# A change to a kernel

A Trainium2 kernel in raw Bass. Each change is traced through the code before it is run; then its result is given, and at the end why.

## The inputs

The reference program's inputs, by name, type and shape:

~~~text
x: float32 [2, 1024, 2048]
ctx_4096: float32 [2, 2048, 2048]
g_xattn: float32 [1]
g_ffn: float32 [1]
L0_xattn_x1_scale: float32 [1]
L0_xattn_x1_zp: float32 [1]
L0_xattn_x2_scale: float32 [1]
L0_xattn_x2_zp: float32 [1]
L0_ffn_U: float32 [2048, 512]
L0_ffn_S: float32 [512]
L0_ffn_V: float32 [2048, 512]
~~~

## The kernel

This version passes the check below. Parts that the changes do not touch are left out, as marked.

~~~python
import concourse.bass as bass
from concourse import mybir
from contextlib import ExitStack
def gated_block_program(nc, x, ctx_in, g_xattn, g_ffn, s1, z1, s2, z2, U, S, V, out):
    f32, bf16, f16, i32 = mybir.dt.float32, mybir.dt.bfloat16, mybir.dt.float16, mybir.dt.int32
    ALU, ACT, AX = mybir.AluOpType, mybir.ActivationFunctionType, mybir.AxisListType
    P = 128
    NB, SEQ, D = x.shape
    RANK = V.shape[1]
    KT = D // P
    RT = RANK // P
    W = 512
    NQ = D // W
    TB = SEQ // P
    NT = NB * TB
    CK = 2
    CQ = KT // CK
    CB = NQ * CQ
    NST = 4
    EPS = 1e-5
    MAGIC = 1.5 * 2.0 ** 23
    XS = 2.0 ** 9
    WS = 2.0 ** 14
    HS = 2.0 ** -15
# ... lines 25 to 27 left out
    V_k = V.rearrange("(k p) r -> p k r", p=P)
    U_o = U.rearrange("(o p) r -> p o r", p=P)
    es = ExitStack()
    with es:
        def sb(name, shape, dt):
            return es.enter_context(nc.sbuf_tensor(name, shape, dt))
        def sem(name):
            return es.enter_context(nc.semaphore(name))
# ... lines 36 to 41 left out
        xT_lo = sb("xT_lo", [P, KT, P], f16)
        piece = sb("piece", [P, 3, W], f32)
        qn = sb("qn", [P, 2, W], bf16)
        stage = sb("stage", [P, NST, CK, W], f32)
# ... lines 46 to 50 left out
        ones_f = sb("ones_f", [P, P], f32)
        ones_b = sb("ones_b", [P, P], bf16)
        par = sb("par", [P, 6], f32)
        s_col = sb("s_col", [P, RT], f32)
# ... lines 55 to 60 left out
        bvec = sb("bvec", [P, 2, 2], f32)
        ssq = sb("ssq", [P, 8 + 2 * NQ], f32)
        wsc = sb("wsc", [P, 1 + NQ, 5], f32)
        us_scale = sb("us_scale", [P, NQ, RT], f32)
        cy = sb("cy", [P, NQ], f32)
        def bank(name):
            return es.enter_context(nc.psum_tensor(name, [P, W], f32))
        acc = [bank("acc0"), bank("acc1")]
        hP = bank("hP")
        yP = [bank("y0"), bank("y1")]
        T = [bank("t0"), bank("t1"), bank("t2")]
        v_raw = u_hl[:, :, :, :, :].rearrange("p n r a w -> p (n r) (a w)").bitcast(f32)
        s_all = xT_hi[:, 0:2 * RT, :].rearrange("p k w -> p (k w)").bitcast(f32)
        junk = qn[:, :, :].rearrange("p a w -> p (a w)")
        (C_R1, C_R2, C_C1, C_C2, C_MC1, C_MC2, C_F1, C_F2, C_A, C_AF1, C_AF2, C_AFF, C_TG1, C_TG2,
         C_T0, C_SMAX, C_SMIN, C_TV) = [const[:, i:i + 1] for i in range(18)]
        P_S1, P_Z1, P_S2, P_Z2, P_G1, P_G2 = [par[:, i:i + 1] for i in range(6)]
        par_in = sem("par_in")
        x_in = sem("x_in")
        s_in = sem("s_in")
        stage_in = [sem(f"stage_in{i}") for i in range(NST)]
        v_in = sem("v_in")
        y_stored = sem("y_stored")
        setup_ready = sem("setup_ready")
        tanh_ready = sem("tanh_ready")
        const_step = sem("const_step")
        ctx_scaled = sem("ctx_scaled")
        ctx_round = sem("ctx_round")
# ... lines 89 to 102 left out
        t_read = sem("t_read")
# ... lines 104 to 113 left out
        sq_done = sem("sq_done")
        norm_sum = sem("norm_sum")
        norm_step = sem("norm_step")
# ... lines 117 to 120 left out
        def base(u):
            return 2 * NQ + (2 * NQ + 1) * u - (NQ if u == NT - 1 else 0)
        def x_piece(u, p):
            return base(u) + p
        def h_piece(u):
            return base(u) + NQ
        def q_piece(t, j):
            return NQ * t + j if t < 2 else base(t - 2) + NQ + 1 + j
        def s1_unit(t, n):
            b, m = t // TB, t % TB
            return NQ * TB * b + (2 * n + m if m < 2 else NQ * m + n)
        def stage_count(c):
            extra = (D // P // CK) // NST if c >= CB else 0
            return 16 * (c // NST + 1 + extra)
        NU = D // P // CK
        N_CONST = 16
        NORM_STEPS = 7
        def boundary_chunks(u):
            b, n = u // TB + 1, u % TB - (TB - 2)
            return list(range(CB * b + CQ * n, CB * b + CQ * (n + 1))) if b < NB and n >= 0 else []
        has_s1 = lambda u: u % TB not in (0, TB - 1)
        has_last = lambda u: u % TB != TB - 1
        def unit_bank(t, n):
            m = t % TB
            return (yP, acc)[n % 2][m] if m < 2 else acc[s1_unit(t, n) % 2]
        def colsum_bank(b, n):
            return acc[0] if b > 0 and n == 0 else hP
        xq = lambda t, n: ring[:, t % 3, n * W:(n + 1) * W]
        tiles_of = lambda b: (TB * b, TB * b + 1)
        block = es.enter_context(nc.Block())
        @block.gpsimd
        def _(pool):
            nc.gpsimd.memset(ident_f[:, :], 0.0)
            nc.gpsimd.memset(ident_b[:, :], 0.0)
            nc.gpsimd.memset(ones_f[:, :], 1.0)
            nc.gpsimd.memset(ones_b[:, :], 1.0).then_inc(setup_ready, 1)
            pool.wait_ge(setup_ready, 1)
            for m in (ident_f, ident_b):
                nc.gpsimd.affine_select(out=m[:, :], in_=m[:, :], compare_op=ALU.not_equal, fill=1.0,
                                        base=0, pattern=[[-1, P]], channel_multiplier=1)\
                    .then_inc(setup_ready, 1)
        @block.sync
        def _(sp):
            def load_x(t):
                if t >= 3:
                    sp.wait_ge(y_stored, 32 * (t - 2))
                if t >= 1:
                    sp.wait_ge(x_in, 16 * t)
                sp.dma_start(ring[:, t % 3, :], x_rows[t * P:(t + 1) * P, :]).then_inc(x_in, 16)
            def load_chunks(b, n, first=0, end=CQ):
                for i in range(first, end):
                    c = CB * b + CQ * n + i
                    if NST <= c < CB or c >= CB + NST:
                        sp.wait_ge(q2_ready, c - NST + 1)
                    elif c >= CB:
                        sp.wait_ge(ut_done, NQ * RT)
                    sp.dma_start(stage[:, c % NST, :, :],
                                 ctx_k[b, :, CK * i:CK * i + CK, n * W:(n + 1) * W])\
                        .then_inc(stage_in[c % NST], 16)
            for i, a in enumerate((s1, z1, s2, z2, g_xattn, g_ffn)):
                with nc.allow_non_contiguous_dma(reason="one scalar to all partitions"):
                    sp.dma_start(par[:, i:i + 1], a.rearrange("(o a) -> o a", o=1).to_broadcast([P, 1]))\
                        .then_inc(par_in, 16)
            with nc.allow_non_contiguous_dma(reason="512 scales"):
                sp.dma_start(s_col[:, :], S.rearrange("(r p) -> p r", p=P)).then_inc(par_in, 16)
            load_x(0)
            load_chunks(0, 0)
            load_x(1)
            load_chunks(0, 1)
            for i in range(4):
                sp.dma_start(v_raw[:, 4 * i:4 * i + 4, :], V_k[:, 4 * i:4 * i + 4, :]).then_inc(v_in, 16)
            sp.dma_start(s_all, S.rearrange("(o a) -> o a", o=1).to_broadcast([P, RANK])).then_inc(s_in, 16)
            load_chunks(0, 2)
            load_chunks(0, 3)
            load_x(2)
            for i in range(NU):
                if i < NST:
                    sp.wait_ge(q2_ready, CB - NST + i + 1)
                else:
                    sp.wait_ge(ut_done, RT * ((i - NST) // 2 + 1))
                sp.dma_start(stage[:, i % NST, :, :], U_o[:, CK * i:CK * i + CK, :])\
                    .then_inc(stage_in[i % NST], 16)
            for u in range(NT - 3):
                if u % TB == TB - 2:
# ... lines 205 to 212 left out
        def _(pe):
            def q_transpose(t, j):
                i = q_piece(t, j)
                pe.wait_ge(q_ready, NQ * t + j + 1)
                if i >= 3:
                    pe.wait_ge(t_read, i - 2)
                dst = T[i % 3][:, 0:W // 2].bitcast(bf16)
                for k in range(4):
                    mm = nc.tensor.transpose(dst[:, k * P:(k + 1) * P], qn[:, j % 2, k * P:(k + 1) * P], ident_b[:, :])
                mm.then_inc(t_written, 1)
            def f_transpose(i):
                pe.wait_ge(t_read, i - 2)
                for k in range(4):
                    mm = nc.tensor.transpose(T[i % 3][:, k * P:(k + 1) * P], piece[:, i % 3, k * P:(k + 1) * P],
                                             ident_f[:, :])
                mm.then_inc(t_written, 1)
            def x_transpose(u, p):
                pe.wait_ge(xs_ready, NQ * u + p + 1)
                f_transpose(x_piece(u, p))
            def colsum(b, n, k0=0, k1=KT):
                if k0 == 0 and b > 0 and n == 0:
                    pe.wait_ge(x1_ready, NQ * TB * b)
                if k0 == 0 and b > 0 and n == 1:
                    pe.wait_ge(h_evac, TB * b)
                if k0 == 0 and n > 0:
                    pe.wait_ge(corr_ready, NQ * b + n)
                for k in range(k0, k1):
                    if k % CK == 0:
                        pe.wait_ge(q2_ready, CB * b + CQ * n + k // CK + 1)
                    mm = nc.tensor.matmul(colsum_bank(b, n)[:, :], ones_b[:, :], q2[:, n, k, :],
                                          start=(k == 0), stop=(k == KT - 1))
                if k1 == KT:
                    mm.then_inc(colsum_done, 1)
            def s1_part(t, n, k0, k1):
                i, b, m = s1_unit(t, n), t // TB, t % TB
                if k0 == 0:
                    pe.wait_ge(t_read, q_piece(t, NQ - 1) + 1)
                    if m >= 2:
                        pe.wait_ge(x1_ready, i - 1)
                    elif n >= 2:
                        pe.wait_ge(x1_ready, s1_unit(t, n - 2) + 1)
                    elif b > 0 and n == 0:
                        pe.wait_ge(y_ready, NQ * TB * b)
                    elif b > 0:
                        pe.wait_ge(x1_ready, NQ * TB * b)
                        pe.wait_ge(corr_ready, NQ * b + 1)
                    if i == 8:
                        pe.wait_ge(split_lo, 2 * KT)
                for k in range(k0, k1):
                    mm = nc.tensor.matmul(unit_bank(t, n)[:, :], qT[:, t % 2, k, :], q2[:, n, k, :],
                                          start=(k == 0), stop=(k == KT - 1))
                if k1 == KT:
                    mm.then_inc(s1_done, 1)
            def mm3(u, k0=0, k1=KT):
                if k0 == 0:
                    pe.wait_ge(corr_ready, NQ * (u // TB + 1))
                    if u == 0:
                        pe.wait_ge(split_lo, KT)
                    else:
                        pe.wait_ge(h_evac, u)
                for k in range(k0, k1):
                    if k % 4 == 0:
                        pe.wait_ge(t_read, x_piece(u, k // 4) + 1)
                    nc.tensor.matmul(hP[:, :], xT_hi[:, k, :], v_hl[:, k, 0, :], start=(k == 0), stop=False)
                    nc.tensor.matmul(hP[:, :], xT_hi[:, k, :], v_hl[:, k, 1, :], start=False, stop=False)
                    mm = nc.tensor.matmul(hP[:, :], xT_lo[:, k, :], v_hl[:, k, 0, :], start=False, stop=(k == KT - 1))
                if k1 == KT:
                    mm.then_inc(mm3_done, 1)
            def mm4(u, n):
                i = NQ * u + n
                if n == 0:
                    pe.wait_ge(t_read, h_piece(u) + 1)
                if u % TB == 0 and n < 2:
                    pe.wait_ge(x1_ready, s1_unit(u + 1, 2) + 1)
                if u == 0:
                    pe.wait_ge(split_lo, KT + RT * NQ if n < 2 else KT + RT * (n + 1))
                if i >= 2:
                    pe.wait_ge(y_ready, i - 1)
                for r in range(RT):
                    nc.tensor.matmul(yP[i % 2][:, :], hT_hi[:, r, :], u_hl[:, n, r, 0, :], start=(r == 0), stop=False)
                    nc.tensor.matmul(yP[i % 2][:, :], hT_hi[:, r, :], u_hl[:, n, r, 1, :], start=False, stop=False)
                    mm = nc.tensor.matmul(yP[i % 2][:, :], hT_lo[:, r, :], u_hl[:, n, r, 0, :],
                                          start=False, stop=(r == RT - 1))
                mm.then_inc(y_done, 1)
            def pair(b):
                t0, t1 = tiles_of(b)
                if b == 0:
                    pe.wait_ge(setup_ready, 3)
                    for j in range(NQ):
                        q_transpose(t0, j)
                for n in range(NQ):
                    if b == 0 or n > 0:
                        colsum(b, n)
                    if b == 0 and n == 2:
                        pe.wait_ge(sq_done, 8)
                        nc.tensor.matmul(T[2][:, 0:8], ones_f[:, :], ssq[:, 0:8], start=True, stop=True)\
                            .then_inc(norm_sum, 1)
                    s1_part(t0, n, 0, KT)
                    if b == 0 and n == 0:
                        for j in range(NQ):
                            q_transpose(t1, j)
                    if n < NQ - 1:
                        s1_part(t1, n, 0, KT)
            def u_norm(n):
                pe.wait_ge(sq_done, 8 + 2 * n + 2)
                if n == 0:
                    pe.wait_ge(x1_ready, s1_unit(0, NQ - 1) + 1)
                    pe.wait_ge(x1_ready, s1_unit(1, 2) + 1)
                else:
                    pe.wait_ge(norm_step, NORM_STEPS * n + 1)
                nc.tensor.matmul(acc[0][:, 0:2], ones_f[:, :], ssq[:, 8 + 2 * n:10 + 2 * n], start=True, stop=True)\
                    .then_inc(norm_sum, 1)
            def u_transpose(n, rs):
                for r in rs:
                    q = RT * n + r
                    if q >= 2:
                        pe.wait_ge(split_lo, KT + q - 1)
                    for k in range(4):
                        i = 2 * n + k // 2
                        mm = nc.tensor.transpose(yP[q % 2][:, k * P:(k + 1) * P],
                                                 stage[:, i % NST, k % 2, r * P:(r + 1) * P], ident_f[:, :])
                    mm.then_inc(ut_done, 1)
            def stage2_block(u):
                t = u + 1
                if has_s1(u):
                    for n in range(NQ - 1):
                        s1_part(t, n, 0, KT)
                        x_transpose(u, n)
                    x_transpose(u, NQ - 1)
                else:
                    if u == 0:
                        pe.wait_ge(norm_step, 1)
                    for p in range(NQ):
                        x_transpose(u, p)
                if u == 0:
                    u_norm(0)
                    for n in range(NQ):
                        u_transpose(n, (0, 1))
                        mm3(u, 4 * n, 4 * n + 2)
                        if n + 1 < NQ:
                            u_norm(n + 1)
                        u_transpose(n, (2, 3))
                        mm3(u, 4 * n + 2, 4 * n + 4)
                else:
                    mm3(u)
                fill = None
                if has_last(u):
                    fill = lambda k0, k1: s1_part(t, NQ - 1, k0, k1)
                elif u + 1 < NT:
                    fill = lambda k0, k1: colsum(u // TB + 1, 0, k0, k1)
                if fill:
                    fill(0, KT // 2)
                pe.wait_ge(h_evac, u + 1)
                f_transpose(h_piece(u))
                if fill:
                    fill(KT // 2, KT)
                q = u + 2 < NT
                for n in range(NQ):
                    mm4(u, n)
                    if q and n < 2:
                        q_transpose(u + 2, n)
                    if q and n == 2:
                        q_transpose(u + 2, 2)
                        q_transpose(u + 2, 3)
# ... lines 377 to 381 left out
        def _(act):
            def chunks(cs):
                for c in cs:
                    act.wait_ge(stage_in[c % NST], stage_count(c))
                    a = stage[:, c % NST, :, :]
                    nc.scalar.activation(a, a, ACT.Relu, bias=P_Z2, scale=C_R2).then_inc(ctx_scaled, 1)
            def sqrt1(t):
                act.wait_ge(ln1_step, 6 * t + 2)
                nc.scalar.activation(ln1[:, 3:4], ln1[:, 2:3], ACT.Sqrt).then_inc(ln1_sqrt, 1)
            def sqrt2(u):
                act.wait_ge(ln2_step, 6 * u + 2)
                nc.scalar.activation(ln2[:, u % 2, 3:4], ln2[:, u % 2, 2:3], ACT.Sqrt).then_inc(ln2_sqrt, 1)
            def relu(t, j):
                i = q_piece(t, j)
                act.wait_ge(ln1_step, 6 * t + 6)
                if i >= 3:
                    act.wait_ge(t_written, i - 2)
                nc.scalar.activation(piece[:, i % 3, :], xq(t, j), ACT.Relu, bias=ln1[:, 6:7], scale=ln1[:, 5:6])\
                    .then_inc(q_relu, 1)
            def centre(t, j):
                i = q_piece(t, j)
                act.wait_ge(q_round, NQ * t + j + 1)
                if NQ * t + j >= 2:
                    ip = q_piece(t, j - 2) if j >= 2 else q_piece(t - 1, j + 2)
                    act.wait_ge(t_written, ip + 1)
                if t >= 2:
                    act.wait_ge(row_step, 2 * (t - 1))
                if t == 2 and j < 2:
                    act.wait_ge(sq_done, 8 + 2 * NQ)
                nc.scalar.activation(qn[:, j % 2, :], piece[:, i % 3, :], ACT.Identity, bias=C_MC1,
                                     accum_out=r1p[:, t % 2, j:j + 1]).then_inc(q_ready, 1)
            def hi(i, dst):
                act.wait_ge(t_written, i + 1)
                nc.scalar.activation(dst, T[i % 3][:, :], ACT.Copy).then_inc(t_hi, 1)
            def h_out(u):
                i = h_piece(u)
                act.wait_ge(mm3_done, u + 1)
                act.wait_ge(t_written, i - 2)
                nc.scalar.activation(piece[:, i % 3, :], hP[:, :], ACT.Copy, scale=HS).then_inc(h_evac, 1)
            def square(i, src):
                if i:
                    act.wait_ge(sq_done, i)
                nc.scalar.activation(junk, src.rearrange("p k w -> p (k w)"), ACT.Square, accum_out=ssq[:, i:i + 1])\
                    .then_inc(sq_done, 1)
            def norm_root(w):
                act.wait_ge(norm_step, NORM_STEPS * w + 1)
                nc.scalar.activation(wsc[:, w, 1:2], wsc[:, w, 0:1], ACT.Sqrt).then_inc(norm_sqrt, 1)
            def v_high(i):
                act.wait_ge(norm_step, NORM_STEPS)
                nc.scalar.activation(v_hl[:, i, 0, :], v_raw[:, i, :], ACT.Copy, scale=wsc[:, 0, 3:4])\
                    .then_inc(split_hi, 1)
            def u_squares(n):
                for i in (2 * n, 2 * n + 1):
                    act.wait_ge(stage_in[i % NST], 16 * (CB // NST + i // NST + 1))
                    square(8 + i, stage[:, i % NST, :, :])
            def u_high(n):
                act.wait_ge(norm_step, NORM_STEPS * (n + 2))
                for r in range(RT):
                    q = RT * n + r
                    act.wait_ge(split_lo, KT)
                    act.wait_ge(ut_done, q + 1)
                    nc.scalar.activation(u_hl[:, n, r, 0, :], yP[q % 2][:, :], ACT.Copy, scale=us_scale[:, n, r:r + 1])\
                        .then_inc(split_hi, 1)
            def pair(b):
                t0, t1 = tiles_of(b)
                if b == 0:
                    act.wait_ge(par_in, 16 * 7)
                    nc.scalar.activation(C_TG1, P_G1, ACT.Tanh).then_inc(tanh_ready, 1)
                    nc.scalar.activation(C_TG2, P_G2, ACT.Tanh).then_inc(tanh_ready, 1)
                    act.wait_ge(const_step, N_CONST)
                    quantise(t0, range(0, CQ))
                    quantise(t1, range(CQ, 2 * CQ))
                    act.wait_ge(v_in, 64)
                    act.wait_ge(t_written, q_piece(t1, NQ - 1) + 1)
                    for i in range(CQ):
                        chunks([2 * CQ + i])
                        square(i, v_raw[:, 2 * i:2 * i + 2, :])
                    chunks([3 * CQ, 3 * CQ + 1])
                    norm_root(0)
                    for i in range(2, CQ):
                        v_high(2 * i - 4)
                        v_high(2 * i - 3)
                        chunks([3 * CQ + i])
                    for i in range(2 * CQ - 4, KT):
                        v_high(i)
                else:
                    chunks(range(CB * b + 2 * CQ, CB * b + CB))
                sqrt2(t0)
            def quantise(t, cs):
                chunks(cs[0:2])
                sqrt1(t)
                chunks(cs[2:3])
                for j in range(3):
                    relu(t, j)
                chunks(cs[3:4])
                centre(t, 0)
                centre(t, 1)
                chunks(cs[4:5])
                relu(t, 3)
                centre(t, 2)
                chunks(cs[5:6])
                centre(t, 3)
                chunks(cs[6:8])
            def stage2_block(u):
                q, t = u + 2 < NT, u + 2
                for p in range(NQ):
                    hi(x_piece(u, p), xT_hi[:, 4 * p:4 * p + 4, :].rearrange("p k w -> p (k w)"))
                if u == 0:
                    u_squares(0)
                    norm_root(1)
                    for n in range(NQ):
                        if n + 1 < NQ:
                            u_squares(n + 1)
                        u_high(n)
                        if n + 1 < NQ:
                            norm_root(n + 2)
                if q:
                    sqrt1(t)
                chunks(boundary_chunks(u)[:5])
                h_out(u)
                hi(h_piece(u), hT_hi[:, :, :].rearrange("p k w -> p (k w)"))
                if q:
                    for j in range(3):
                        relu(t, j)
                    centre(t, 0)
                    centre(t, 1)
                if has_last(u):
                    sqrt2(u + 1)
                if q:
                    relu(t, 3)
                    centre(t, 2)
                    centre(t, 3)
                chunks(boundary_chunks(u)[5:])
                for hf in range(2):
                    act.wait_ge(y_ready, NQ * u + 2 * hf + 2)
                    act.dma_start(out_rows[u * P:(u + 1) * P, hf * D // 2:(hf + 1) * D // 2],
                                  ring[:, u % 3, hf * D // 2:(hf + 1) * D // 2]).then_inc(y_stored, 16)
            for b in range(NB):
                pair(b)
                for u in range(TB * b, TB * b + TB):
                    stage2_block(u)
            act.wait_ge(y_stored, 32 * NT)
        const_steps = [0]
        @block.vector
        def _(dve):
            ts, stt, tt = nc.vector.tensor_scalar, nc.vector.scalar_tensor_tensor, nc.vector.tensor_tensor
            def step(ins):
                const_steps[0] += 1
                ins.then_inc(const_step, 1)
                dve.wait_ge(const_step, const_steps[0])
            def constants():
                dve.wait_ge(par_in, 16 * 7)
                for s, r in ((P_S1, C_R1), (P_S2, C_R2)):
                    step(nc.vector.reciprocal(r, s))
                for z, c, mc, f in ((P_Z1, C_C1, C_MC1, C_F1), (P_Z2, C_C2, C_MC2, C_F2)):
                    step(ts(C_T0, z, 0.0, 255.0, ALU.max, ALU.min))
                    step(ts(mc, C_T0, MAGIC, None, ALU.add))
                    step(ts(c, mc, MAGIC, None, ALU.subtract))
                    step(tt(f, z, c, ALU.subtract))
                    step(ts(mc, mc, -1.0, None, ALU.mult))
                dve.wait_ge(tanh_ready, 2)
                step(stt(C_A, C_TG1, P_S1, P_S2, ALU.mult, ALU.mult))
                step(stt(C_AF1, C_A, -1.0, C_F1, ALU.mult, ALU.mult))
                step(stt(C_AF2, C_A, -1.0, C_F2, ALU.mult, ALU.mult))
                step(stt(C_AFF, C_AF1, -float(D), C_F2, ALU.mult, ALU.mult))
            def largest_s():
                dve.wait_ge(s_in, 16)
                step(nc.vector.tensor_reduce(C_SMAX, s_all, AX.X, ALU.max))
                step(nc.vector.tensor_reduce(C_SMIN, s_all, AX.X, ALU.min))
                step(stt(C_SMAX, C_SMIN, -1.0, C_SMAX, ALU.mult, ALU.max))
            def stats1(t):
                s = 6 * t
                dve.wait_ge(x_in, 16 * (t + 1))
                if t >= 1:
                    dve.wait_ge(q_relu, NQ * t)
                for n in range(NQ):
                    ins = nc.vector.bn_stats(st1[:, n, :], xq(t, n))
                ins.then_inc(ln1_step, 1)
                dve.wait_ge(ln1_step, s + 1)
                nc.vector.bn_aggr(ln1[:, 0:2], st1[:, :, :]).then_inc(ln1_agg, 1)
                dve.wait_ge(ln1_agg, t + 1)
                ts(ln1[:, 2:3], ln1[:, 1:2], EPS, None, ALU.add).then_inc(ln1_step, 1)
                dve.wait_ge(ln1_sqrt, t + 1)
                nc.vector.reciprocal(ln1[:, 4:5], ln1[:, 3:4]).then_inc(ln1_step, 1)
                dve.wait_ge(ln1_step, s + 3)
                stt(ln1[:, 7:8], ln1[:, 4:5], ln1[:, 2:3], ln1[:, 4:5], ALU.mult, ALU.mult).then_inc(ln1_step, 1)
                dve.wait_ge(ln1_step, s + 4)
                ts(ln1[:, 7:8], ln1[:, 7:8], -0.5, 1.5, ALU.mult, ALU.add).then_inc(ln1_agg2, 1)
                dve.wait_ge(ln1_agg2, 2 * t + 1)
                stt(ln1[:, 5:6], ln1[:, 4:5], C_R1, ln1[:, 7:8], ALU.mult, ALU.mult).then_inc(ln1_step, 1)
                dve.wait_ge(ln1_step, s + 5)
                stt(ln1[:, 7:8], ln1[:, 0:1], -1.0, ln1[:, 5:6], ALU.mult, ALU.mult).then_inc(ln1_agg2, 1)
                dve.wait_ge(ln1_agg2, 2 * t + 2)
                tt(ln1[:, 6:7], ln1[:, 7:8], P_Z1, ALU.add).then_inc(ln1_step, 1)
            def stats2(u):
                s, v = 6 * u, ln2[:, u % 2, :]
                dve.wait_ge(st2_ready, s1_unit(u, NQ - 1) + 1)
                nc.vector.bn_aggr(v[:, 0:2], st2[:, u % 2, :, :]).then_inc(ln2_step, 1)
                dve.wait_ge(ln2_step, s + 1)
                ts(v[:, 2:3], v[:, 1:2], EPS, None, ALU.add).then_inc(ln2_step, 1)
                dve.wait_ge(ln2_sqrt, u + 1)
                nc.vector.reciprocal(v[:, 4:5], v[:, 3:4]).then_inc(ln2_step, 1)
                dve.wait_ge(ln2_step, s + 3)
                stt(v[:, 7:8], v[:, 4:5], v[:, 2:3], v[:, 4:5], ALU.mult, ALU.mult).then_inc(ln2_step, 1)
                dve.wait_ge(ln2_step, s + 4)
                ts(v[:, 6:7], v[:, 7:8], -0.5, 1.5, ALU.mult, ALU.add).then_inc(ln2_step, 1)
                dve.wait_ge(ln2_step, s + 5)
                stt(v[:, 5:6], v[:, 4:5], XS, v[:, 6:7], ALU.mult, ALU.mult).then_inc(ln2_step, 1)
            def chunk(c):
                b, n, i = c // CB, c % CB // CQ, c % CQ
                a = stage[:, c % NST, :, :]
                dve.wait_ge(ctx_scaled, c + 1)
                ts(a, a, 255.0, MAGIC, ALU.min, ALU.add).then_inc(ctx_round, 1)
                dve.wait_ge(ctx_round, c + 1)
                if b > 0 and i == 0:
                    dve.wait_ge(s1_done, s1_unit(TB * b - 1, n) + 1)
                ts(q2[:, n, CK * i:CK * i + CK, :], a, C_MC2, None, ALU.add).then_inc(q2_ready, 1)
            def column_correction(b, n):
                dve.wait_ge(colsum_done, NQ * b + n + 1)
                ts(corr[:, n * W:(n + 1) * W], colsum_bank(b, n)[:, :], C_AF1, C_AFF, ALU.mult, ALU.add).then_inc(corr_ready, 1)
            def row_correction(t):
                dve.wait_ge(q_ready, NQ * (t + 1))
                nc.vector.tensor_reduce(bvec[:, t % 2, 0:1], r1p[:, t % 2, :], AX.X, ALU.add).then_inc(row_step, 1)
                dve.wait_ge(row_step, 2 * t + 1)
                tt(bvec[:, t % 2, 1:2], bvec[:, t % 2, 0:1], C_AF2, ALU.mult).then_inc(row_step, 1)
            def x1_unit(t, n):
                i = s1_unit(t, n)
                dve.wait_ge(row_step, 2 * t + 2)
                dve.wait_ge(q_relu, NQ * (t + 1))
                dve.wait_ge(corr_ready, NQ * (t // TB) + n + 1)
                stt(xq(t, n), xq(t, n), bvec[:, t % 2, 1:2], corr[:, n * W:(n + 1) * W], ALU.add, ALU.add)\
                    .then_inc(xc_ready, 1)
                dve.wait_ge(xc_ready, i + 1)
                dve.wait_ge(s1_done, i + 1)
                stt(xq(t, n), unit_bank(t, n)[:, :], C_A, xq(t, n), ALU.mult, ALU.add).then_inc(x1_ready, 1)
                dve.wait_ge(x1_ready, i + 1)
                nc.vector.bn_stats(st2[:, t % 2, n, :], xq(t, n)).then_inc(st2_ready, 1)
            def norm_piece(u, p):
                i = x_piece(u, p)
                if p == 0:
                    dve.wait_ge(ln2_step, 6 * u + 6)
                dve.wait_ge(t_written, i - 2)
                ts(piece[:, i % 3, :], xq(u, p), ln2[:, u % 2, 0:1], ln2[:, u % 2, 5:6], ALU.subtract, ALU.mult)\
                    .then_inc(xs_ready, 1)
            def lo(u, p):
                if p < NQ:
                    i, k = x_piece(u, p), slice(4 * p, 4 * p + 4)
                    h, l = xT_hi[:, k, :], xT_lo[:, k, :]
                else:
                    i, h, l = h_piece(u), hT_hi[:, :, :], hT_lo[:, :, :]
                flat = lambda a: a.rearrange("p k w -> p (k w)")
                dve.wait_ge(t_hi, 5 * u + p + 1)
                tt(flat(l), T[i % 3][:, :], flat(h), ALU.subtract).then_inc(t_read, 1)
            def round_piece(t, j):
                i = q_piece(t, j)
                dve.wait_ge(q_relu, NQ * t + j + 1)
                ts(piece[:, i % 3, :], piece[:, i % 3, :], 255.0, MAGIC, ALU.min, ALU.add).then_inc(q_round, 1)
            def qT_piece(t, j):
                i = q_piece(t, j)
                dve.wait_ge(t_written, i + 1)
                nc.vector.tensor_copy(qT[:, t % 2, 4 * j:4 * j + 4, :].rearrange("p k w -> p (k w)"),
                                      T[i % 3][:, 0:W // 2].bitcast(bf16)).then_inc(t_read, 1)
            def y_unit(u, n):
                i = NQ * u + n
                dve.wait_ge(y_done, i + 1)
                stt(xq(u, n), yP[i % 2][:, :], cy[:, n:n + 1], xq(u, n), ALU.mult, ALU.add).then_inc(y_ready, 1)
            def quantise(t, cs):
                stats1(t)
                chunk(cs[0])
                if t > 0:
                    column_correction(0, 0)
                chunk(cs[1])
                chunk(cs[2])
                for j in range(3):
                    round_piece(t, j)
                chunk(cs[3])
                qT_piece(t, 0)
                chunk(cs[4])
                round_piece(t, 3)
                qT_piece(t, 1)
                qT_piece(t, 2)
                chunk(cs[5])
                qT_piece(t, 3)
                row_correction(t)
                chunk(cs[6])
                chunk(cs[7])
            def pair(b):
                t0, t1 = tiles_of(b)
                if b == 0:
                    quantise(t0, range(0, CQ))
                    quantise(t1, range(CQ, 2 * CQ))
                ahead = 1 if b == 0 else 2
                for n in range(NQ):
                    for i in range(CQ):
                        if b == 0 and n == 1 and i == 4:
                            largest_s()
                        if b == 0 and n == 2 and i == 2:
                            v_norm()
                        if b == 0 and n == 2 and i >= 2:
                            v_low(2 * i - 4)
                            v_low(2 * i - 3)
                        if n + ahead < NQ and (b, n) != (0, 0):
                            chunk(CB * b + CQ * (n + ahead) + i)
                        if i == 1 and n > 0:
                            column_correction(b, n)
                    if b == 0 and n == 2:
                        for i in range(2 * CQ - 4, KT):
                            v_low(i)
                    x1_unit(t0, n)
                    if n < NQ - 1:
                        x1_unit(t1, n)
                stats2(t0)
            def norm(w, sums, factor):
                s, v = NORM_STEPS * w, wsc[:, w, :]
                dve.wait_ge(norm_sum, w + 1)
                nc.vector.tensor_reduce(v[:, 0:1], sums, AX.X, ALU.add).then_inc(norm_step, 1)
                dve.wait_ge(norm_sqrt, w + 1)
                ts(v[:, 1:2], v[:, 1:2], factor, 1e-30, ALU.mult, ALU.max).then_inc(norm_step, 1)
                dve.wait_ge(norm_step, s + 2)
                ts(v[:, 2:3].bitcast(i32), v[:, 1:2].bitcast(i32), 0x7F800000, None, ALU.bitwise_and)\
                    .then_inc(norm_step, 1)
                dve.wait_ge(norm_step, s + 3)
                nc.vector.reciprocal(v[:, 3:4], v[:, 2:3]).then_inc(norm_step, 1)
                dve.wait_ge(norm_step, s + 4)
                ts(v[:, 3:4], v[:, 3:4], WS, None, ALU.mult).then_inc(norm_step, 1)
                dve.wait_ge(norm_step, s + 5)
            def v_norm():
                norm(0, T[2][:, 0:8], 1.0)
                ts(C_TV, wsc[:, 0, 2:3], 1.0 / (XS * HS * WS * WS), None, ALU.mult).then_inc(norm_step, 1)
                dve.wait_ge(norm_step, NORM_STEPS - 1)
                tt(C_TV, C_TV, C_TG2, ALU.mult).then_inc(norm_step, 1)
                dve.wait_ge(norm_step, NORM_STEPS)
            def v_low(i):
                dve.wait_ge(split_hi, i + 1)
                stt(v_hl[:, i, 1, :], v_raw[:, i, :], wsc[:, 0, 3:4], v_hl[:, i, 0, :], ALU.mult, ALU.subtract)\
                    .then_inc(split_lo, 1)
            def u_norm(n):
                w = n + 1
                norm(w, acc[0][:, 0:2], C_SMAX)
                tt(cy[:, n:n + 1], wsc[:, w, 2:3], C_TV, ALU.mult).then_inc(norm_step, 1)
                ts(us_scale[:, n, :], s_col[:, :], wsc[:, w, 3:4], None, ALU.mult).then_inc(norm_step, 1)
                dve.wait_ge(norm_step, NORM_STEPS * (w + 1))
            def u_low(n):
                for r in range(RT):
                    q = RT * n + r
                    dve.wait_ge(split_hi, KT + q + 1)
                    stt(u_hl[:, n, r, 1, :], yP[q % 2][:, :], us_scale[:, n, r:r + 1], u_hl[:, n, r, 0, :],
                        ALU.mult, ALU.subtract).then_inc(split_lo, 1)
            def stage2_block(u):
                q, t = u + 2 < NT, u + 2
                cs = boundary_chunks(u)
                if u % TB == 0:
                    for p in range(3):
                        norm_piece(u, p)
                for p in range(NQ):
                    if has_s1(u) and p < 3:
                        x1_unit(u + 1, p)
                    lo(u, p)
                    if p == 0:
                        norm_piece(u, 3)
                if u == 0:
                    u_norm(0)
                    for n in range(NQ):
                        u_low(n)
                        if n + 1 < NQ:
                            u_norm(n + 1)
                if q:
                    stats1(t)
                for c in cs[:5]:
                    chunk(c)
                lo(u, NQ)
                if q:
                    for j in range(3):
                        round_piece(t, j)
                if has_last(u):
                    x1_unit(u + 1, NQ - 1)
                    stats2(u + 1)
                elif u + 1 < NT:
                    column_correction(u // TB + 1, 0)
                for n in range(NQ):
                    if n == NQ - 1 and (u + 1) % TB:
                        for p in range(3):
                            norm_piece(u + 1, p)
                    y_unit(u, n)
                    if q and n < 2:
                        qT_piece(t, n)
                    if q and n == 0:
                        round_piece(t, 3)
                    if q and n == 2:
                        qT_piece(t, 2)
                        qT_piece(t, 3)
                    for c in cs[5 + n:6 + n]:
                        chunk(c)
                if q:
                    row_correction(t)
            constants()
            for b in range(NB):
                pair(b)
                for u in range(TB * b, TB * b + TB):
                    stage2_block(u)
_INS = ['x', 'ctx_4096', 'g_xattn', 'g_ffn', 'L0_xattn_x1_scale', 'L0_xattn_x1_zp', 'L0_xattn_x2_scale',
        'L0_xattn_x2_zp', 'L0_ffn_U', 'L0_ffn_S', 'L0_ffn_V']
_OUTS = [((2, 1024, 2048), 'float32')]
def kernel(**inputs):
# ... lines 786 to 791 left out
    for name in _INS:
        a = _np.ascontiguousarray(inputs[name])
        arrays[f"in_{name}_dram"] = a
        args.append(nc.dram_tensor(f"in_{name}_dram", a.shape, _mybir.dt.from_np(a.dtype), kind="ExternalInput").ap())
    for i, (shape, dtype) in enumerate(_OUTS):
        dt = _mybir.dt.from_np(_np.dtype(dtype))
        args.append(nc.dram_tensor(f"out_{i}_dram", shape, dt, kind="ExternalOutput").ap())
# ... lines 799 to 802 left out
~~~

## The check

Each version is built for the chip and then run in the instruction-level simulator with its race detector on. The run must end, and the outputs must be finite and agree with the reference within bounds. A version can fail by a data race, a semaphore race, a deadlock, NaN or inf, wrong values, a read of memory that it has not written, or a refusal by the build. The simulator fills memory that was never written with NaN and refuses most reads of bytes that still belong to an earlier tile.

## Change 1, to the kernel above

~~~diff
--- before.py
+++ after.py
@@ -71,7 +71,8 @@
         T = [bank("t0"), bank("t1"), bank("t2")]
         v_raw = u_hl[:, :, :, :, :].rearrange("p n r a w -> p (n r) (a w)").bitcast(f32)
         s_all = xT_hi[:, 0:2 * RT, :].rearrange("p k w -> p (k w)").bitcast(f32)
-        junk = qn[:, :, :].rearrange("p a w -> p (a w)")
+        junk_v = xT_lo[:, 0:8, :].rearrange("p k w -> p (k w)").bitcast(bf16)
+        junk_u = qn[:, :, :].rearrange("p a w -> p (a w)")
         (C_R1, C_R2, C_C1, C_C2, C_MC1, C_MC2, C_F1, C_F2, C_A, C_AF1, C_AF2, C_AFF, C_TG1, C_TG2,
          C_T0, C_SMAX, C_SMIN, C_TV) = [const[:, i:i + 1] for i in range(18)]
         P_S1, P_Z1, P_S2, P_Z2, P_G1, P_G2 = [par[:, i:i + 1] for i in range(6)]
@@ -79,7 +80,7 @@
         x_in = sem("x_in")
         s_in = sem("s_in")
         stage_in = [sem(f"stage_in{i}") for i in range(NST)]
-        v_in = sem("v_in")
+        v_in = [sem(f"v_in{i}") for i in range(4)]
         y_stored = sem("y_stored")
         setup_ready = sem("setup_ready")
         tanh_ready = sem("tanh_ready")
@@ -134,6 +135,7 @@
             return 16 * (c // NST + 1 + extra)
         NU = D // P // CK
         N_CONST = 16
+        N_FIRST = 2
         NORM_STEPS = 7
         def boundary_chunks(u):
             b, n = u // TB + 1, u % TB - (TB - 2)
@@ -177,18 +179,12 @@
                     sp.dma_start(stage[:, c % NST, :, :],
                                  ctx_k[b, :, CK * i:CK * i + CK, n * W:(n + 1) * W])\
                         .then_inc(stage_in[c % NST], 16)
-            for i, a in enumerate((s1, z1, s2, z2, g_xattn, g_ffn)):
-                with nc.allow_non_contiguous_dma(reason="one scalar to all partitions"):
-                    sp.dma_start(par[:, i:i + 1], a.rearrange("(o a) -> o a", o=1).to_broadcast([P, 1]))\
-                        .then_inc(par_in, 16)
-            with nc.allow_non_contiguous_dma(reason="512 scales"):
-                sp.dma_start(s_col[:, :], S.rearrange("(r p) -> p r", p=P)).then_inc(par_in, 16)
             load_x(0)
             load_chunks(0, 0)
             load_x(1)
-            load_chunks(0, 1)
             for i in range(4):
-                sp.dma_start(v_raw[:, 4 * i:4 * i + 4, :], V_k[:, 4 * i:4 * i + 4, :]).then_inc(v_in, 16)
+                load_chunks(0, 1, 2 * i, 2 * i + 2)
+                sp.dma_start(v_raw[:, 4 * i:4 * i + 4, :], V_k[:, 4 * i:4 * i + 4, :]).then_inc(v_in[i], 16)
             sp.dma_start(s_all, S.rearrange("(o a) -> o a", o=1).to_broadcast([P, RANK])).then_inc(s_in, 16)
             load_chunks(0, 2)
             load_chunks(0, 3)
@@ -303,24 +299,23 @@
                 for n in range(NQ):
                     if b == 0 or n > 0:
                         colsum(b, n)
-                    if b == 0 and n == 2:
-                        pe.wait_ge(sq_done, 8)
-                        nc.tensor.matmul(T[2][:, 0:8], ones_f[:, :], ssq[:, 0:8], start=True, stop=True)\
-                            .then_inc(norm_sum, 1)
                     s1_part(t0, n, 0, KT)
                     if b == 0 and n == 0:
                         for j in range(NQ):
                             q_transpose(t1, j)
                     if n < NQ - 1:
                         s1_part(t1, n, 0, KT)
+                    if b == 0 and n == 0:
+                        pe.wait_ge(sq_done, 8)
+                        pe.wait_ge(t_read, q_piece(t1, NQ - 1) + 1)
+                        nc.tensor.matmul(T[2][:, 0:8], ones_f[:, :], ssq[:, 0:8], start=True, stop=True)\
+                            .then_inc(norm_sum, 1)
             def u_norm(n):
                 pe.wait_ge(sq_done, 8 + 2 * n + 2)
                 if n == 0:
                     pe.wait_ge(x1_ready, s1_unit(0, NQ - 1) + 1)
                     pe.wait_ge(x1_ready, s1_unit(1, 2) + 1)
-                else:
-                    pe.wait_ge(norm_step, NORM_STEPS * n + 1)
-                nc.tensor.matmul(acc[0][:, 0:2], ones_f[:, :], ssq[:, 8 + 2 * n:10 + 2 * n], start=True, stop=True)\
+                nc.tensor.matmul(acc[0][:, 2 * n:2 * n + 2], ones_f[:, :], ssq[:, 8 + 2 * n:10 + 2 * n], start=True, stop=True)\
                     .then_inc(norm_sum, 1)
             def u_transpose(n, rs):
                 for r in rs:
@@ -346,12 +341,13 @@
                         x_transpose(u, p)
                 if u == 0:
                     u_norm(0)
+                    u_norm(1)
                     for n in range(NQ):
                         u_transpose(n, (0, 1))
                         mm3(u, 4 * n, 4 * n + 2)
-                        if n + 1 < NQ:
+                        u_transpose(n, (2, 3))
+                        if 1 <= n < NQ - 1:
                             u_norm(n + 1)
-                        u_transpose(n, (2, 3))
                         mm3(u, 4 * n + 2, 4 * n + 4)
                 else:
                     mm3(u)
@@ -418,7 +414,7 @@
                 act.wait_ge(mm3_done, u + 1)
                 act.wait_ge(t_written, i - 2)
                 nc.scalar.activation(piece[:, i % 3, :], hP[:, :], ACT.Copy, scale=HS).then_inc(h_evac, 1)
-            def square(i, src):
+            def square(i, src, junk):
                 if i:
                     act.wait_ge(sq_done, i)
                 nc.scalar.activation(junk, src.rearrange("p k w -> p (k w)"), ACT.Square, accum_out=ssq[:, i:i + 1])\
@@ -433,10 +429,13 @@
             def u_squares(n):
                 for i in (2 * n, 2 * n + 1):
                     act.wait_ge(stage_in[i % NST], 16 * (CB // NST + i // NST + 1))
-                    square(8 + i, stage[:, i % NST, :, :])
-            def u_high(n):
+                    square(8 + i, stage[:, i % NST, :, :], junk_u)
+            def v_squares(i):
+                act.wait_ge(v_in[i // 2], 16)
+                square(i, v_raw[:, 2 * i:2 * i + 2, :], junk_v)
+            def u_high(n, rs):
                 act.wait_ge(norm_step, NORM_STEPS * (n + 2))
-                for r in range(RT):
+                for r in rs:
                     q = RT * n + r
                     act.wait_ge(split_lo, KT)
                     act.wait_ge(ut_done, q + 1)
@@ -445,25 +444,28 @@
             def pair(b):
                 t0, t1 = tiles_of(b)
                 if b == 0:
+                    for i, a in enumerate((s1, z1, s2, z2, g_xattn, g_ffn)):
+                        with nc.allow_non_contiguous_dma(reason="one scalar to all partitions"):
+                            act.dma_start(par[:, i:i + 1], a.rearrange("(o a) -> o a", o=1).to_broadcast([P, 1]))\
+                                .then_inc(par_in, 16)
+                    with nc.allow_non_contiguous_dma(reason="512 scales"):
+                        act.dma_start(s_col[:, :], S.rearrange("(r p) -> p r", p=P)).then_inc(par_in, 16)
                     act.wait_ge(par_in, 16 * 7)
                     nc.scalar.activation(C_TG1, P_G1, ACT.Tanh).then_inc(tanh_ready, 1)
                     nc.scalar.activation(C_TG2, P_G2, ACT.Tanh).then_inc(tanh_ready, 1)
-                    act.wait_ge(const_step, N_CONST)
+                    act.wait_ge(const_step, N_FIRST)
                     quantise(t0, range(0, CQ))
                     quantise(t1, range(CQ, 2 * CQ))
-                    act.wait_ge(v_in, 64)
+                    chunks([2 * CQ, 2 * CQ + 1])
+                    norm_root(0)
+                    for i in range(2 * CQ + 2, CB):
+                        v_high(i - 2 * CQ - 2)
+                        chunks([i])
+                    for i in range(KT - 2, KT):
+                        v_high(i)
                     act.wait_ge(t_written, q_piece(t1, NQ - 1) + 1)
-                    for i in range(CQ):
-                        chunks([2 * CQ + i])
-                        square(i, v_raw[:, 2 * i:2 * i + 2, :])
-                    chunks([3 * CQ, 3 * CQ + 1])
-                    norm_root(0)
-                    for i in range(2, CQ):
-                        v_high(2 * i - 4)
-                        v_high(2 * i - 3)
-                        chunks([3 * CQ + i])
-                    for i in range(2 * CQ - 4, KT):
-                        v_high(i)
+                    u_squares(0)
+                    u_squares(1)
                 else:
                     chunks(range(CB * b + 2 * CQ, CB * b + CB))
                 sqrt2(t0)
@@ -474,26 +476,39 @@
                 for j in range(3):
                     relu(t, j)
                 chunks(cs[3:4])
+                if t == 0:
+                    act.wait_ge(const_step, N_CONST)
                 centre(t, 0)
                 centre(t, 1)
                 chunks(cs[4:5])
                 relu(t, 3)
                 centre(t, 2)
+                if t > 0:
+                    v_squares(0)
+                    v_squares(1)
                 chunks(cs[5:6])
                 centre(t, 3)
-                chunks(cs[6:8])
+                if t > 0:
+                    v_squares(2)
+                    v_squares(3)
+                for i in (6, 7):
+                    chunks(cs[i:i + 1])
+                    if t > 0:
+                        v_squares(2 * i - 8)
+                        v_squares(2 * i - 7)
             def stage2_block(u):
                 q, t = u + 2 < NT, u + 2
                 for p in range(NQ):
                     hi(x_piece(u, p), xT_hi[:, 4 * p:4 * p + 4, :].rearrange("p k w -> p (k w)"))
                 if u == 0:
-                    u_squares(0)
                     norm_root(1)
+                    norm_root(2)
                     for n in range(NQ):
-                        if n + 1 < NQ:
+                        u_high(n, (0, 1))
+                        if 1 <= n < NQ - 1:
                             u_squares(n + 1)
-                        u_high(n)
-                        if n + 1 < NQ:
+                        u_high(n, (2, 3))
+                        if 1 <= n < NQ - 1:
                             norm_root(n + 2)
                 if q:
                     sqrt1(t)
@@ -529,11 +544,12 @@
                 const_steps[0] += 1
                 ins.then_inc(const_step, 1)
                 dve.wait_ge(const_step, const_steps[0])
-            def constants():
+            def first_constants():
                 dve.wait_ge(par_in, 16 * 7)
                 for s, r in ((P_S1, C_R1), (P_S2, C_R2)):
                     step(nc.vector.reciprocal(r, s))
-                for z, c, mc, f in ((P_Z1, C_C1, C_MC1, C_F1), (P_Z2, C_C2, C_MC2, C_F2)):
+            def constants():
+                for z, c, mc, f in ((P_Z2, C_C2, C_MC2, C_F2), (P_Z1, C_C1, C_MC1, C_F1)):
                     step(ts(C_T0, z, 0.0, 255.0, ALU.max, ALU.min))
                     step(ts(mc, C_T0, MAGIC, None, ALU.add))
                     step(ts(c, mc, MAGIC, None, ALU.subtract))
@@ -549,7 +565,7 @@
                 step(nc.vector.tensor_reduce(C_SMAX, s_all, AX.X, ALU.max))
                 step(nc.vector.tensor_reduce(C_SMIN, s_all, AX.X, ALU.min))
                 step(stt(C_SMAX, C_SMIN, -1.0, C_SMAX, ALU.mult, ALU.max))
-            def stats1(t):
+            def stats1_sums(t):
                 s = 6 * t
                 dve.wait_ge(x_in, 16 * (t + 1))
                 if t >= 1:
@@ -561,6 +577,12 @@
                 nc.vector.bn_aggr(ln1[:, 0:2], st1[:, :, :]).then_inc(ln1_agg, 1)
                 dve.wait_ge(ln1_agg, t + 1)
                 ts(ln1[:, 2:3], ln1[:, 1:2], EPS, None, ALU.add).then_inc(ln1_step, 1)
+            def stats1(t):
+                s = 6 * t
+                if t > 0:
+                    stats1_sums(t)
+                else:
+                    constants()
                 dve.wait_ge(ln1_sqrt, t + 1)
                 nc.vector.reciprocal(ln1[:, 4:5], ln1[:, 3:4]).then_inc(ln1_step, 1)
                 dve.wait_ge(ln1_step, s + 3)
@@ -673,20 +695,19 @@
                 ahead = 1 if b == 0 else 2
                 for n in range(NQ):
                     for i in range(CQ):
-                        if b == 0 and n == 1 and i == 4:
+                        if b == 0 and n == 0 and i == 0:
                             largest_s()
-                        if b == 0 and n == 2 and i == 2:
+                        if b == 0 and n == 1 and i == 2:
                             v_norm()
-                        if b == 0 and n == 2 and i >= 2:
-                            v_low(2 * i - 4)
-                            v_low(2 * i - 3)
+                        if b == 0 and (n == 1 and i >= 2 or n == 2):
+                            v_low(CQ * (n - 1) + i - 2)
                         if n + ahead < NQ and (b, n) != (0, 0):
                             chunk(CB * b + CQ * (n + ahead) + i)
                         if i == 1 and n > 0:
                             column_correction(b, n)
                     if b == 0 and n == 2:
-                        for i in range(2 * CQ - 4, KT):
-                            v_low(i)
+                        v_low(KT - 2)
+                        v_low(KT - 1)
                     x1_unit(t0, n)
                     if n < NQ - 1:
                         x1_unit(t1, n)
@@ -717,7 +738,7 @@
                     .then_inc(split_lo, 1)
             def u_norm(n):
                 w = n + 1
-                norm(w, acc[0][:, 0:2], C_SMAX)
+                norm(w, acc[0][:, 2 * n:2 * n + 2], C_SMAX)
                 tt(cy[:, n:n + 1], wsc[:, w, 2:3], C_TV, ALU.mult).then_inc(norm_step, 1)
                 ts(us_scale[:, n, :], s_col[:, :], wsc[:, w, 3:4], None, ALU.mult).then_inc(norm_step, 1)
                 dve.wait_ge(norm_step, NORM_STEPS * (w + 1))
@@ -741,9 +762,10 @@
                         norm_piece(u, 3)
                 if u == 0:
                     u_norm(0)
+                    u_norm(1)
                     for n in range(NQ):
                         u_low(n)
-                        if n + 1 < NQ:
+                        if 1 <= n < NQ - 1:
                             u_norm(n + 1)
                 if q:
                     stats1(t)
@@ -774,7 +796,8 @@
                         chunk(c)
                 if q:
                     row_correction(t)
-            constants()
+            stats1_sums(0)
+            first_constants()
             for b in range(NB):
                 pair(b)
                 for u in range(TB * b, TB * b + TB):
~~~

### Trace

1. Hunks in order.
- `junk` splits into `junk_v` (`xT_lo[:, 0:8, :]` as bf16) and `junk_u` (`qn`).
- `v_in` becomes four semaphores; `N_FIRST = 2` is added.
- SP: the `par`/`s_col` loads leave; V loads interleave with chunks 8..15.
- PE `pair`: the `T[2][:, 0:8]` sum moves to n == 0, after `sq_done >= 8` and `t_read >= 8`.
- PE `u_norm`: output `acc[0][:, 2n:2n+2]`; the `norm_step` wait for n > 0 is removed.
- PE `stage2_block(0)`: `u_norm(0)`, `u_norm(1)` up front, later ones after `u_transpose(n, (2, 3))`.
- ACT: `square` takes `junk`; `v_squares` is new; `u_high` splits by `rs`.
- ACT `pair(0)`: issues the `par` DMAs, waits `const_step >= 2`, reorders `v_high`, ends its `b == 0` branch with `u_squares(0)`, `u_squares(1)`.
- ACT `quantise`: `const_step >= 16` before `centre(0, 0)`; `v_squares` when t > 0.
- ACT `stage2_block(0)`: `norm_root(1)`, `norm_root(2)` first.
- DVE: `first_constants`/`constants` split, Z2 first; `stats1_sums(0)` first; `largest_s`, `v_norm`, `v_low` earlier; `u_norm` reads `acc[0][:, 2n:2n+2]`; `u_norm(0)`, `u_norm(1)` back to back.

2. Sizes: D = 2048, KT = 16, NQ = 4, CQ = 8, CB = 32, TB = 8, NT = 16. `s_all` is `2*RT*128` f16 = `RT*128` f32, RANK = 512, RT = 4. NU = 8. `junk_v` has 8 × 128 = 1024 two-byte elements; `v_raw[:, 2i:2i+2, :]` has 2 × 512 = 1024. The shapes match. ACT writes `junk_v` in squares 0..7; DVE `lo(0, p)` writes `xT_lo` after `t_hi`, which ACT increments after squares 8..11, and square 8 waits `sq_done >= 8`. That orders the two writers.

3. Constants. Does ACT read a constant early? After `const_step >= 2`, `chunks` reads `C_R2` (step 2) and `P_Z2` (`par_in >= 112` waited). `sqrt1(0)` waits `ln1_step >= 2`, given by `stats1_sums(0)`. `centre` reads `C_MC1`: with Z2 first, its last write is step 2 + 5 + 5 = 12, and `const_step >= 16` covers it. The total is 2 + 10 + 4 = 16, matching `N_CONST`; `largest_s` comes later. DVE `chunk(0)` reads `C_MC2` after `constants()` inside `stats1(0)`, each step self-waited. No cycle: `constants` needs only `tanh_ready`, which ACT gives before its `const_step` waits.

4. V squares and SP. SP order: chunks 8, 9, V0, 10, 11, V1, 12, 13, V2, 14, 15, V3. Chunk c waits `q2_ready >= c - 3`. ACT `quantise(1)`: `v_squares(0), (1)` need V0 after chunk 12 is scaled; `(2), (3)` need V1 after chunk 13; `(4), (5)` need V2 after chunk 14; `(6), (7)` need V3 after chunk 15. V3 is issued after chunk 15, which needs `q2_ready >= 12`, from DVE `chunk(11)`, earlier than `chunk(15)`. Each `v_in[i]` carries one DMA, so 16 means landed. These waits resolve.

5. The moved `T[2]` sum. `q_piece(1, 3) + 1 = 8`: all eight `qT_piece` reads are complete, including i = 5 in `T[2]`. DVE `v_norm` reads after `norm_sum >= 1`. The next PE writes to `T[2]` come after `pe.wait_ge(norm_step, 1)` at u == 0. Is there a cycle? PE waits `sq_done >= 8` at the end of n = 0; what ACT needs from PE to reach `v_squares(7)`, `colsum(0, 0)` and the `q_transpose(1, j)` included, is already issued. ACT `norm_root(0)` after chunks 16, 17 waits `norm_step >= 1`; DVE `v_norm` at n = 1, i = 2 follows `chunk(16)`, `chunk(17)` and `column_correction(0, 1)`, which needs `colsum(0, 1)`, issued right after the sum. It closes.

6. `v_high`/`v_low`. ACT: `v_high(0)`, chunk 18, ..., `v_high(13)`, chunk 31, then 14, 15. DVE: n = 1, i = 2..7 gives `v_low(0..5)` with chunks 18..23; n = 2, i = 0..7 gives 6..13 with chunks 24..31; then 14, 15. `split_lo` reaches 16 = KT. PE's `split_lo >= 32` wait at `i == 8` belongs to tile 2, in `stage2_block(1)`, unaffected.

7. `u_squares(0), (1)` in `pair(0)`. Squares 8..11 read stage slots 0..3 at count 16 × 9 = 144, after eight context chunks per slot. U loads 0..3 wait `q2_ready >= 29..32`, reached at DVE n = 2 without `sqrt2(0)`. `junk_u` follows `t_written >= 8`, so `qn` is free. U loads 4, 5 wait `ut_done >= 4`; `u_transpose(0)` follows PE `u_norm(1)`, which waits `sq_done >= 12`. Loads 6, 7 wait `ut_done >= 8`, also later. Slots are safe.

8. `acc[0]`, PE `u_norm(0)` and `u_norm(1)`. PE issues `u_norm(0)`: waits `sq_done >= 10`, `x1_ready`, writes columns 0:2, `norm_sum` becomes 2. PE `u_norm(1)` waits only `sq_done >= 12`, already met since `pair(0)`, and writes columns 2:4 of the same bank on all 128 partitions; `norm_sum` becomes 3. DVE `u_norm(0)` runs `norm(1, acc[0][:, 0:2])`, which waits `norm_sum >= 2` and then reads the bank. Does anything order that read after the second matmul? The removed line `pe.wait_ge(norm_step, NORM_STEPS * n + 1)` put the read before it. The read now waits only for the first matmul. Before it DVE runs `lo(0, 3)`, which needs `t_hi >= 4`, after `t_written` of `x_transpose(0, 3)`; PE issues that before `u_norm(0)`, so it says nothing about `u_norm(1)`. The semaphore chain leaves the DVE read and the PE write unordered. The Trainium skill, page "PSUM — Partial Sum Buffer", states that two engines on one bank and quadrant collide even at disjoint columns, and that guarding must be by bank. This is a bank conflict, present in the program's ordering on every schedule.

9. Later trips. PE `u_norm(2)` comes after `u_transpose(1, (2, 3))`; q = 7 waits `split_lo >= 16 + 6`, given by DVE `u_low(1)`, which follows `u_norm(0)` and `u_norm(1)` with self-waits on `norm_step`. So both earlier reads are complete. DVE reads 4:6 after `norm_sum >= 4`; PE `u_norm(3)` follows q = 11 waiting `split_lo >= 26`, from `u_low(2)`, after DVE `u_norm(2)`. These trips are ordered. The `start=True` of each sum clears bits, not data, so columns 0:2 keep their values.

10. Deadlock at n = 1. ACT: `u_high(1, (0, 1))`, `u_squares(2)` (loads 4, 5 after `ut_done >= 4`), `u_high(1, (2, 3))` (`ut_done >= 8`), `norm_root(3)` waiting `norm_step >= 22`. PE `u_norm(2)` needs `sq_done >= 14`, given; DVE `u_norm(2)` follows `u_low(1)`. At the start, `norm_root(2)` waits `norm_step >= 15`, from DVE `norm(2)` after `norm_sum >= 3`. `u_high(3)` waits 35 = 7 × 5, the total. n = 2 follows the same pattern with `sq_done >= 16`. No cycle appears.

11. Omitted lines include the rest of SP's loop and the PE driver; they are not guessed at.

12. Forecast. Counts, shapes and waits close everywhere except step 8: the DVE read of `acc[0][:, 0:2]` is unordered with the PE write of `acc[0][:, 2:4]` in the same bank. The bytes are disjoint, so values would likely survive, and the outcome depends on the conflict being judged by bank, as the check names. The expected first failure is a PSUM bank conflict.

Verdict before the run: it fails with a data race (chance of passing: 30 in 100).

### Result

The version failed with a data race.

~~~text
PsumBankConflict: PSUM bank conflict (core 0): DVE READ(acc0) and the earlier PE WRITE(acc0) both use PSUM bank 0, partitions 0-31, and nothing orders them: the earlier instruction is PE instruction #227 and engine DVE is only synchronized with PE instructions through #226.
Prior Instruction I-556 :  PE Matmult wait:S[sq_done]>=12 out=[dt.float32@acc0_set+2:[[512, 128], [1, 2]]] in=[dt.float32@ssq_set+10:[[16, 128], [1, 2]], dt.float32@ones_f_set:[[128, 128], [1, 128]]] start_tensor_calc=True stop_tensor_calc=True tile_size=(128, 128) tile_position=(0, 0)  update:S[norm_sum]++1
Current Instruction I-5743 : DVE TensorReduce wait:S[norm_sum]>=2 out=[dt.float32@wsc_set+5:[[25, 128], [1, 1]]] in=[dt.float32@acc0_set:[[512, 128], [1, 2]]] op=AluOpType.add axis=AxisListType.X  update:S[norm_step]++1
~~~

## Trying a fix

Step 8 found this: PE #227 is `u_norm(1)` writing `acc0+2` under `sq_done>=12`, while the DVE TensorReduce waits only `norm_sum>=2`, synchronizing through #226. Restoring the removed `norm_step` wait puts each read before the next sum; steps 9's later sums hold too.

~~~diff
--- before.py
+++ after.py
@@ -316,4 +316,6 @@
                     pe.wait_ge(x1_ready, s1_unit(0, NQ - 1) + 1)
                     pe.wait_ge(x1_ready, s1_unit(1, 2) + 1)
+                else:
+                    pe.wait_ge(norm_step, NORM_STEPS * n + 1)
                 nc.tensor.matmul(acc[0][:, 2 * n:2 * n + 2], ones_f[:, :], ssq[:, 8 + 2 * n:10 + 2 * n], start=True, stop=True)\
                     .then_inc(norm_sum, 1)
~~~

For n = 1 the wait is `norm_step >= 8`, the increment of the DVE reduction that reads columns 0:2. DVE reaches it after `lo(0, 3)`, whose transposes PE issued earlier, so no cycle forms. The later counts, 15 and 22, are already implied by `split_lo`. The early V squares, separate columns and ACT order stay. The remaining risk is a race hidden behind the first one, or in left-out lines. Chance of passing: 84 in 100.

The patched version passed the check.

The pass confirms that the pair is ordered; the patched version was not run on a chip. The patch cures the fault. It gives up an overlap: the sum of `u_norm(1)`, and the transposes queued behind it on PE, wait for DVE's reduction of columns 0:2. The early V squares and separate columns stay. For n = 2 and 3 the wait adds nothing to the `split_lo` chain, and no run tested that chain alone.

## Why change 1 failed

The rule comes from the Trainium skill, page "PSUM — Partial Sum Buffer": two engines on one bank and quadrant collide even at disjoint columns, so the guard goes by bank and quadrant, not by address. In the passing kernel `pe.wait_ge(norm_step, NORM_STEPS * n + 1)` protected the read. For n = 1 it waits for 8, the reduce's own increment after the seven of `v_norm`. On a chip, that page reports status 1004 and mostly wrong data for the colliding reader whenever the accesses overlap in time.

The trace in hindsight. Step 8 decided it, naming the pair and the removed wait. Its "guarding must be by bank" is stricter than the page, which asks for bank and quadrant and calls the guard by bank the simple version; here both engines use all 128 partitions, so the finding stands.

Step 12 is false in "values would likely survive". The PSUM page states that colliding readers mostly get wrong data, disjoint columns included. Its "as the check names" is false too: the check's text lists a data race and does not mention banks. The result settles the doubt: the message names a bank and partitions 0-31, although the columns are disjoint.

Step 9's ordering through `split_lo >= 22` and `>= 26` holds in the code, but that chain alone was not run: the patched version also has the direct `norm_step` waits of 15 and 22. Steps 5, 8 and 9 assume the PE call order of the left-out driver, noted in step 11. The trace named no second fault, and the patched version showed none.

To carry over. When a wait is dropped because successive matmuls now write different columns of one PSUM bank, check that each reader on another engine is ordered against every matmul into that bank and quadrant, not only the one whose columns it reads.
